# A change to a kernel

A Trainium2 kernel in Tile for eight cores. Each change is traced through the code before it is run; then its result is given, and at the end why.

## The inputs

From the reference program:

~~~python
kernel_name = 'mk_xattn_ffn_d1_seqx_r8_38d9ca'
~~~

The reference program's inputs, by name, type and shape, before any split over the cores:

~~~text
x: bfloat16 [8, 256, 256]
ctx_2048: bfloat16 [8, 1601, 256]
L0_xattn_W_fc: bfloat16 [256, 256]
L0_xattn_b_fc: bfloat16 [256]
L0_xattn_W_q: bfloat16 [256, 256]
L0_xattn_b_q: bfloat16 [256]
L0_xattn_W_k: bfloat16 [256, 256]
L0_xattn_b_k: bfloat16 [256]
L0_xattn_W_v: bfloat16 [256, 256, 1, 1]
L0_xattn_b_v: bfloat16 [256]
L0_ffn_gate_w: bfloat16 [256, 8]
L0_ffn_base_gate_up: bfloat16 [256, 1024]
L0_ffn_base_down: bfloat16 [512, 256]
L0_ffn_expert_gate_up: bfloat16 [8, 256, 1024]
L0_ffn_expert_down: bfloat16 [8, 512, 256]
~~~

## The kernel

This version passes the check below.

~~~python
import concourse.tile as tile
from concourse import bass, mybir
from concourse.masks import make_identity
F32 = mybir.dt.float32
BF = mybir.dt.bfloat16
FH = mybir.dt.float16
I32 = mybir.dt.int32
ACT = mybir.ActivationFunctionType
OP = mybir.AluOpType
AX = mybir.AxisListType
P = 128
NK = 1601
NT = 13
NP = NT * P
CH = [(0, 3), (3, 7), (7, 11), (11, 13)]
NSUB = 384
H = 16
DG = 16
E = 8
MARGIN = 65.0
CORES = ("core_a", "core_b", "hbm")
def input_shard_spec():
    return {"x": (CORES, None, None), "ctx_2048": (CORES, None, None)}
def ktile(j):
    return (j * P, min(P, NK - j * P))
class Kern:
    def __init__(self, tc, ins, outs):
        self.tc, self.nc, self.ins, self.out = tc, tc.nc, ins, outs[0]
    def load(self):
        nc, ins, sb = self.nc, self.ins, self.const
        x, ctx = ins["x"], ins["ctx_2048"]
        row = lambda n: ins[n][:].rearrange("(o f) -> o f", o=1)
        def rows(n, eng, part=1):
            t = sb.tile([part, 256], BF, name=n)
            eng.dma_start(out=t[:], in_=row(n) if part == 1 else row(n).broadcast_to([part, 256]))
            return t
        def w2(n, eng):
            w = sb.tile([P, 2, 256], BF, name=n)
            src = ins["L0_xattn_" + n]
            src = src[:, :, 0, 0] if n == "W_v" else src[:, :]
            eng.dma_start(out=w[:], in_=src.rearrange("(t p) f -> p t f", p=P))
            return w
        self.c, self.w = [], {}
        for a, (j0, j1) in enumerate(CH):
            self.c.append(sb.tile([P, j1 - j0, 256], BF, name=f"c{a}"))
        self.x = sb.tile([P, 2, 256], BF, name="x_sb")
        def cload(a):
            j0, j1 = CH[a]
            full = min(j1 * P, NK) // P - j0
            nc.sync.dma_start(out=self.c[a][:, 0:full, :], in_=ctx[0, j0 * P : (j0 + full) * P].rearrange("(j p) f -> p j f", p=P))
            if (j0 + full) < j1:
                nc.sync.dma_start(out=self.c[a][: NK - (j0 + full) * P, full, :], in_=ctx[0, (j0 + full) * P : NK])
        cload(0)
        self.w["W_fc"] = w2("W_fc", nc.scalar)
        nc.scalar.dma_start(out=self.x[:], in_=x[0].rearrange("(t p) f -> p t f", p=P))
        self.bfr = rows("L0_xattn_b_fc", nc.gpsimd)
        self.bkr = rows("L0_xattn_b_k", nc.gpsimd)
        self.bqr = rows("L0_xattn_b_q", nc.gpsimd)
        self.w["W_k"] = w2("W_k", nc.sync)
        self.w["W_q"] = w2("W_q", nc.scalar)
        cload(1)
        cload(2)
        cload(3)
        self.w["W_v"] = w2("W_v", nc.sync)
        self.bfb = sb.tile([P, 256], BF, name="bfb")
        nc.sync.dma_start(out=self.bfb[:], in_=row("L0_xattn_b_fc").broadcast_to([P, 256]))
        self.bvb = rows("L0_xattn_b_v", nc.sync, P)
        self.gw = sb.tile([64, 4, E], BF, name="gw")
        nc.sync.dma_start(out=self.gw[:], in_=ins["L0_ffn_gate_w"][:, :].rearrange("(c p) e -> p c e", p=64))
        self.wgu, self.wd = [], []
        for e in range(E + 1):
            gu = ins["L0_ffn_base_gate_up"][:, :] if e == 0 else ins["L0_ffn_expert_gate_up"][e - 1]
            dn = ins["L0_ffn_base_down"][:, :] if e == 0 else ins["L0_ffn_expert_down"][e - 1]
            a = sb.tile([P, 4, 512], BF, name=f"wgu{e}")
            for half in range(2):
                nc.sync.dma_start(out=a[64 * half : 64 * half + 64], in_=gu[:, 512 * half : 512 * half + 512].rearrange("(c p) f -> p c f", p=64))
            b = sb.tile([P, 4, 256], BF, name=f"wd{e}")
            nc.sync.dma_start(out=b[:], in_=dn.rearrange("(c p) f -> p c f", p=P))
            self.wgu.append(a)
            self.wd.append(b)
    def consts(self):
        nc, sb = self.nc, self.const
        self.idb = sb.tile([P, P], BF, name="idb")
        make_identity(nc, self.idb[:])
        self.idh = sb.tile([P, P], FH, name="idh")
        nc.gpsimd.tensor_copy(out=self.idh[:], in_=self.idb[:])
        self.one = sb.tile([1, 1], BF, name="one")
        nc.vector.memset(self.one[:], 1.0)
        self.wqT = sb.tile([P, 2, H, 32], BF, name="wqT")
        self.wkT = sb.tile([P, 2, H, 32], BF, name="wkT")
        nc.vector.memzero(self.wkT[:])
        nc.gpsimd.memzero(self.wqT[:])
        self.pm = sb.tile([P, 2], F32, name="pm")
        nc.vector.memset(self.pm[:], 0.0)
        for j in range(4):
            nc.vector.memset(self.pm[32 * j : 32 * j + 32, j % 2 : j % 2 + 1], 0.25)
        self.bpad = sb.tile([1, 2, H, 32], BF, name="bpad")
        nc.vector.memzero(self.bpad[:])
        nc.vector.memset(self.bpad[:, 0, :, 16:17], 1.0)
        self.Mp = sb.tile([P, 2, 4, 320], FH, name="Mp")
        nc.gpsimd.memzero(self.Mp[:])
        self.V = [sb.tile([P, H, 17], FH, name=f"V{j}") for j in range(NT)]
        nc.gpsimd.memset(self.V[NT - 1][:], 0.0)
        for j in range(NT):
            n = min(P, NK - j * P)
            nc.gpsimd.memset(self.V[j][:n, :, 16:17], 1.0)
        self.kT = [sb.tile([P, NP], FH, name=f"kT{g}") for g in range(4)]
        for g in range(4):
            nc.gpsimd.memset(self.kT[g][:, NK:NP], 0.0)
    def wtrans(self, n, dst, padded, eng):
        nc = self.nc
        ps = self.p1.tile([P, 2, 256], BF, name="p1")
        for ic in range(2):
            for oc in range(2):
                nc.tensor.transpose(ps[:, ic, oc * P : (oc + 1) * P], self.w[n][:, oc, ic * P : (ic + 1) * P], self.idb[:])
        if padded:
            o, i = dst[:].rearrange("p c h d -> p (c h) d")[:, :, 0:16], ps[:].rearrange("p c (h d) -> p (c h) d", d=16)
        else:
            o, i = dst[:], ps[:]
        if eng == "v":
            nc.vector.tensor_copy(out=o, in_=i)
        else:
            nc.scalar.copy(o, i)
    def biascols(self):
        nc, sb = self.nc, self.const
        for k, r in ((0, self.bkr), (1, self.bqr)):
            nc.gpsimd.tensor_copy(out=self.bpad[:, k, :, 0:16], in_=r[:].rearrange("p (h d) -> p h d", d=16))
        ps = self.p1.tile([P, 10], F32, name="p1")
        for oc in range(2):
            nc.tensor.matmul(ps[:, 8 + oc : 9 + oc], lhsT=self.bfr[:, oc * P : (oc + 1) * P], rhs=self.one[:], start=True, stop=True)
        for k in range(2):
            for g in range(4):
                nc.tensor.matmul(ps[:, k * 4 + g : k * 4 + g + 1], lhsT=self.bpad[:, k, g * 4 : g * 4 + 4, :].rearrange("p h d -> p (h d)"), rhs=self.one[:], start=True, stop=True)
        self.bc = sb.tile([P, 10], F32, name="bc")
        nc.vector.tensor_copy(out=self.bc[:], in_=ps[:])
    def rsqrt(self, v, nm):
        nc, sb = self.nc, self.small
        y = sb.tile([P, 1], F32, name=nm + "y")
        t = sb.tile([P, 1], F32, name=nm + "t")
        nc.vector.tensor_single_scalar(out=t[:].bitcast(I32), in_=v.bitcast(I32), scalar=1, op=OP.logical_shift_right)
        nc.vector.tensor_scalar(out=y[:].bitcast(I32), in0=t[:].bitcast(I32), scalar1=-1.0, scalar2=1597463007.0, op0=OP.mult, op1=OP.add)
        for _ in range(3):
            nc.vector.scalar_tensor_tensor(out=t[:], in0=y[:], scalar=v, in1=y[:], op0=OP.mult, op1=OP.mult)
            nc.vector.tensor_scalar(out=t[:], in0=t[:], scalar1=-0.5, scalar2=1.5, op0=OP.mult, op1=OP.add)
            nc.vector.tensor_mul(out=y[:], in0=y[:], in1=t[:])
        return y
    def stats(self, src, nm):
        nc, sb = self.nc, self.small
        mv = sb.tile([P, 2], F32, name=nm + "mv")
        st = sb.tile([P, 6], F32, name=nm + "st")
        nc.vector.bn_stats(out=st[:], in_=src)
        nc.vector.bn_aggr(out=mv[:], in_=st[:])
        nc.vector.tensor_scalar(out=mv[:, 1:2], in0=mv[:, 1:2], scalar1=1e-5, scalar2=None, op0=OP.add)
        return mv
    def query(self):
        nc, sb = self.nc, self.const
        r = sb.tile([P, 2, 256], FH, name="r")
        mvs = [self.stats(self.x[:, t, :], f"l1{t}") for t in range(2)]
        sd = self.small.tile([P, 2], F32, name="sd")
        for t in range(2):
            nc.scalar.activation(sd[:, t : t + 1], mvs[t][:, 1:2], ACT.Sqrt)
        nc.vector.reciprocal(out=sd[:], in_=sd[:])
        for t in range(2):
            nc.vector.tensor_scalar(out=r[:, t, :], in0=self.x[:, t, :], scalar1=mvs[t][:, 0:1], scalar2=sd[:, t : t + 1], op0=OP.subtract, op1=OP.mult)
        ps = self.p1.tile([P, 2, 256], FH, name="p1")
        for c in range(2):
            for t in range(2):
                nc.tensor.transpose(ps[:, c, t * P : (t + 1) * P], r[:, t, c * P : (c + 1) * P], self.idh[:])
        rT = sb.tile([P, 2, 256], FH, name="rT")
        nc.vector.tensor_copy(out=rT[:], in_=ps[:])
        refT = sb.tile([P, 2, 256], FH, name="refT")
        for oc in range(2):
            ps = self.p1.tile([P, 256], F32, name="p1")
            for ic in range(2):
                nc.tensor.matmul(ps[:], lhsT=self.wfT[:, ic, oc * P : (oc + 1) * P], rhs=rT[:, ic, :], start=ic == 0, stop=ic == 1)
            nc.scalar.activation(refT[:, oc, :], ps[:], ACT.Relu, bias=self.bc[:, 8 + oc : 9 + oc])
        self.q0 = []
        for g in range(4):
            ps = self.p1.tile([P, 256], F32, name="p1")
            for c in range(2):
                nc.tensor.matmul(ps[:], lhsT=self.wqT[:, c, g * 4 : g * 4 + 4, :].rearrange("p h d -> p (h d)"), rhs=refT[:, c, :], start=c == 0, stop=c == 1)
            q = sb.tile([P, 2, 2, P], FH, name=f"q0{g}")
            for b in range(2):
                nc.vector.tensor_scalar(out=q[:, :, b, :], in0=ps[:].rearrange("p (t q) -> p t q", t=2), scalar1=self.bc[:, 4 + g : 5 + g], scalar2=self.pm[:, b : b + 1], op0=OP.add, op1=OP.mult)
            self.q0.append(q)
        self.rT = rT
    def residual(self):
        nc, sb = self.nc, self.const
        self.xr = []
        for t in range(2):
            ps = self.p1.tile([P, 256], F32, name="p1")
            for c in range(2):
                nc.tensor.matmul(ps[:], lhsT=self.rT[:, c, t * P : (t + 1) * P], rhs=self.wfT[:, c, :], start=c == 0, stop=c == 1)
            xb = sb.tile([P, 256], F32, name=f"xb{t}")
            nc.gpsimd.tensor_add(out=xb[:], in0=self.x[:, t, :], in1=self.bvb[:])
            xr = sb.tile([P, 256], F32, name=f"xr{t}")
            nc.vector.tensor_add(out=xr[:], in0=ps[:], in1=self.bfb[:])
            nc.vector.scalar_tensor_tensor(out=xr[:], in0=xr[:], scalar=0.0, in1=xb[:], op0=OP.max, op1=OP.add)
            self.xr.append(xr)
    def keys(self, a):
        nc, sb = self.nc, self.const
        j0, j1 = CH[a]
        k0, n = j0 * P, min(j1 * P, NK) - j0 * P
        cT = sb.tile([P, 2, 512], BF, name=f"cT{a}")
        ps = self.aff.tile([P, 2, 1024], BF, name="aff")
        for c in range(2):
            for j in range(j1 - j0):
                w = min(P, n - j * P)
                nc.tensor.transpose(ps[:, c, j * P : j * P + w], self.c[a][:w, j, c * P : (c + 1) * P], self.idb[:w, :w])
            if a > 0 or c == 0:
                nc.vector.tensor_copy(out=cT[:, c, :n], in_=ps[:, c, :n])
            else:
                nc.scalar.copy(cT[:, c, :n], ps[:, c, :n])
        sT = sb.tile([P, 2, 512], FH, name=f"supT{a}")
        ps = self.aff.tile([P, 2, 512], F32, name="aff")
        for oc in range(2):
            for ic in range(2):
                nc.tensor.matmul(ps[:, oc, :n], lhsT=self.wfT[:, ic, oc * P : (oc + 1) * P], rhs=cT[:, ic, :n], start=ic == 0, stop=ic == 1)
            if oc == 0:
                nc.scalar.activation(sT[:, oc, :n], ps[:, oc, :n], ACT.Relu, bias=self.bc[:, 8 + oc : 9 + oc])
            else:
                nc.vector.tensor_scalar(out=sT[:, oc, :n], in0=ps[:, oc, :n], scalar1=self.bc[:, 8 + oc : 9 + oc], scalar2=0.0, op0=OP.add, op1=OP.max)
        self.supT.append(sT)
        for g in range(4):
            self.kgroup(a, g, g % 2 == 0 and a < 2)
    def kgroup(self, a, g, act):
        nc = self.nc
        j0, j1 = CH[a]
        k0, n = j0 * P, min(j1 * P, NK) - j0 * P
        ps = self.p1.tile([P, 512], F32, name="p1")
        for c in range(2):
            nc.tensor.matmul(ps[:, :n], lhsT=self.wkT[:, c, g * 4 : g * 4 + 4, :].rearrange("p h d -> p (h d)"), rhs=self.supT[a][:, c, :n], start=c == 0, stop=c == 1)
        if act:
            nc.scalar.activation(self.kT[g][:, k0 : k0 + n], ps[:, :n], ACT.Identity, bias=self.bc[:, g : g + 1])
        else:
            nc.vector.tensor_scalar(out=self.kT[g][:, k0 : k0 + n], in0=ps[:, :n], scalar1=self.bc[:, g : g + 1], scalar2=None, op0=OP.add)
    def values(self, a):
        nc = self.nc
        j0, j1 = CH[a]
        for j in range(j0, j1, 2):
            ps = self.p1.tile([P, 2, 256], F32, name="p1")
            for jj in range(j, min(j + 2, j1)):
                w = min(P, NK - jj * P)
                for c in range(2):
                    nc.tensor.matmul(ps[:w, jj - j, :], lhsT=self.supT[a][:, c, (jj - j0) * P : (jj - j0) * P + w], rhs=self.wvT[:, c, :], start=c == 0, stop=c == 1)
                nc.vector.tensor_copy(out=self.V[jj][:w, :, 0:16], in_=ps[:w, jj - j, :].rearrange("p (h d) -> p h d", d=16))
    def shift(self, t, g, nsub):
        nc = self.nc
        nm = self.small.tile([P, 2, 2], F32, name="nm", bufs=4)
        for b in range(2):
            pr = [self.p1.tile([P, 512], F32, name="p1") for r in range(2)]
            for r in range(2):
                s = slice(64 * r, 64 * r + 64)
                nc.tensor.matmul(pr[r][:, :nsub], lhsT=self.q0[g][s, t, b, :], rhs=self.kT[g][s, :nsub], start=True, stop=True)
            for r in range(2):
                nc.vector.tensor_reduce(out=nm[:, b, r : r + 1], in_=pr[r][:, :nsub], axis=AX.X, op=OP.max, negate=True)
        nc.vector.tensor_scalar(out=self.Mp[:, t, g, :].rearrange("p (b x) -> p b x", b=2)[:, :, 16:128:64], in0=nm[:], scalar1=-MARGIN, scalar2=None, op0=OP.add)
        ps = self.p1.tile([P, 2, P], FH, name="p1")
        for b in range(2):
            nc.tensor.transpose(ps[:, b, :], self.Mp[:, t, g, b * P : (b + 1) * P], self.idh[:])
        qb = self.const.tile([P, 2, P], FH, name=f"qb{t}{g}")
        nc.vector.tensor_add(out=qb[:], in0=ps[:], in1=self.q0[g][:, t, :, :])
        return qb
    def scores(self, t, g, qb):
        nc = self.nc
        pt = self.work.tile([P, NT, 4, P], BF, name="pt", bufs=3)
        for j0 in range(0, NT, 2):
            nj = min(2, NT - j0)
            ps = self.aff.tile([P, 2, 2, 256], F32, name="aff")
            for j in range(j0, j0 + nj):
                for r in range(2):
                    s = slice(64 * r, 64 * r + 64)
                    nc.tensor.matmul(ps[:, r, j - j0, :], lhsT=self.kT[g][s, j * P : (j + 1) * P], rhs=qb[s].rearrange("p b q -> p (b q)"), start=True, stop=True)
            nc.scalar.activation(pt[:, j0 : j0 + nj].rearrange("p k (r b) q -> p r k (b q)", r=2), ps[:, :, :nj, :], ACT.Exp)
        return pt
    def weigh(self, t, g, pt):
        nc = self.nc
        acc = [self.p1.tile([P, 4, 17], F32, name="p1") for r in range(2)]
        for j in range(NT):
            for h in range(4):
                for r in range(2):
                    s = slice(64 * r, 64 * r + 64)
                    nc.tensor.matmul(acc[r][:, h, :], lhsT=pt[s, j, h, :], rhs=self.V[j][s, g * 4 + h, :], start=(j == 0 and h == 0), stop=(j == NT - 1), skip_group_check=True)
        rec = self.small.tile([P, 4], F32, name="rec", bufs=4)
        at = self.small.tile([P, 4, 17], F32, name="at", bufs=2)
        nc.vector.tensor_copy(out=at[:], in_=acc[0][:])
        nc.vector.tensor_add(out=at[:], in0=at[:], in1=acc[1][:])
        nc.gpsimd.tensor_copy(out=self.S[:, t, g * 4 : g * 4 + 4], in_=at[:, :, 16])
        nc.vector.reciprocal(out=rec[:], in_=at[:, :, 16])
        nc.vector.tensor_mul(out=at[:, :, 0:16], in0=at[:, :, 0:16], in1=rec[:].unsqueeze(2).to_broadcast([P, 4, 16]))
        nc.vector.tensor_add(out=self.x1[t][:, g * 64 : (g + 1) * 64].rearrange("p (h d) -> p h d", d=16), in0=at[:, :, 0:16], in1=self.xr[t][:, g * 64 : (g + 1) * 64].rearrange("p (h d) -> p h d", d=16))
    def route(self, t):
        nc, sb = self.nc, self.small
        mv = self.stats(self.x1[t][:], f"l2{t}")
        y = self.rsqrt(mv[:, 1:2], f"r2{t}")
        h = self.work.tile([P, 4, 2, 64], FH, name="h", bufs=2)
        nc.vector.tensor_scalar(out=h[:], in0=self.x1[t][:].rearrange("p (c k) -> p c k", c=4).unsqueeze(2).to_broadcast([P, 4, 2, 64]), scalar1=mv[:, 0:1], scalar2=y[:, 0:1], op0=OP.subtract, op1=OP.mult)
        ps = self.p1.tile([P, 4, P], FH, name="p1")
        for c in range(4):
            nc.tensor.transpose(ps[:, c, :], h[:, c].rearrange("p a k -> p (a k)"), self.idh[:])
        hT = self.work.tile([P, 4, P], FH, name="hT", bufs=2)
        nc.vector.tensor_copy(out=hT[:], in_=ps[:])
        ps = self.p1.tile([P, E], F32, name="p1")
        for c in range(4):
            nc.tensor.matmul(ps[:], lhsT=hT[0:64, c, :], rhs=self.gw[:, c, :], start=c == 0, stop=c == 3)
        lg = sb.tile([P, E], F32, name=f"lg{t}")
        nc.vector.tensor_copy(out=lg[:], in_=ps[:])
        m8 = sb.tile([P, 8], F32, name=f"m8{t}")
        nc.vector.max(out=m8[:], in_=lg[:])
        nm = sb.tile([P, 1], F32, name=f"nm1{t}")
        nc.vector.tensor_scalar(out=nm[:], in0=m8[:, 0:1], scalar1=-1.0, scalar2=None, op0=OP.mult)
        ex = sb.tile([P, E], F32, name=f"ex{t}")
        nc.scalar.activation(ex[:], lg[:], ACT.Exp, bias=nm[:])
        cm = sb.tile([P, E], F32, name=f"cm{t}")
        sm = sb.tile([P, 1], F32, name=f"sm{t}")
        nc.vector.scalar_tensor_tensor(out=cm[:], in0=lg[:], scalar=m8[:, 1:2], in1=ex[:], op0=OP.is_ge, op1=OP.mult, accum_out=sm[:])
        nc.vector.reciprocal(out=sm[:], in_=sm[:])
        nc.vector.tensor_scalar(out=cm[:], in0=cm[:], scalar1=sm[:, 0:1], scalar2=0.5 if t == 0 else 1.0, op0=OP.mult, op1=OP.mult)
        return hT, cm
    def expert(self, t, e, hT, cm):
        nc = self.nc
        gp = [self.p1.tile([P, 4, P], F32, name="p1") for r in range(2)]
        for i in range(4):
            for c in range(4):
                for r in range(2):
                    s = slice(64 * r, 64 * r + 64)
                    nc.tensor.matmul(gp[r][:, i, :], lhsT=self.wgu[e][s, c, i * P : (i + 1) * P], rhs=hT[s, c, :], start=c == 0, stop=c == 3)
        ac = self.work.tile([P, 4, P], BF, name="ac", bufs=2)
        if t == 0:
            th = self.work.tile([P, 4, P], BF, name="th", bufs=2)
            nc.scalar.activation(th[:], gp[0][:], ACT.Tanh, scale=0.5)
            a = self.work.tile([P, 4, P], F32, name="a", bufs=2)
            nc.vector.scalar_tensor_tensor(out=a[:], in0=th[:], scalar=1.0, in1=gp[0][:], op0=OP.add, op1=OP.mult)
        else:
            a = self.work.tile([P, 4, P], F32, name="a", bufs=2)
            nc.scalar.activation(a[:], gp[0][:], ACT.Silu)
        nc.vector.tensor_mul(out=ac[:], in0=a[:], in1=gp[1][:])
        y = [self.p1.tile([P, 256], F32, name="p1") for r in range(2)]
        for i in range(4):
            for r in range(2):
                s = slice(64 * r, 64 * r + 64)
                nc.tensor.matmul(y[r][:], lhsT=ac[s, i, :], rhs=self.wd[e][s, i, :], start=i == 0, stop=i == 3)
        sc = (0.5 if t == 0 else 1.0) if e == 0 else cm[:, e - 1 : e]
        for r in range(2):
            out = self.o[:, t, :] if e == E and r == 1 else self.x1[t][:]
            nc.vector.scalar_tensor_tensor(out=out, in0=y[r][:], scalar=sc, in1=self.x1[t][:], op0=OP.mult, op1=OP.add)
    def run(self):
        tc, nc = self.tc, self.nc
        from contextlib import ExitStack
        with ExitStack() as es:
            self.const = es.enter_context(tc.sbuf_pool(name="const", bufs=1))
            self.work = es.enter_context(tc.sbuf_pool(name="work", bufs=2))
            self.small = es.enter_context(tc.sbuf_pool(name="small", bufs=2))
            self.aff = es.enter_context(tc.psum_pool(name="aff", bufs=2))
            self.p1 = es.enter_context(tc.psum_pool(name="p1", bufs=4))
            self.load()
            self.consts()
            sb = self.const
            self.wfT = sb.tile([P, 2, 256], BF, name="wfT")
            self.wvT = sb.tile([P, 2, 256], BF, name="wvT")
            self.S = sb.tile([P, 2, H], F32, name="S")
            self.x1 = [sb.tile([P, 256], F32, name=f"x1{t}") for t in range(2)]
            self.o = sb.tile([P, 2, 256], BF, name="o")
            self.supT = []
            self.wtrans("W_fc", self.wfT, False, "v")
            self.wtrans("W_k", self.wkT, True, "v")
            self.biascols()
            self.keys(0)
            self.wtrans("W_q", self.wqT, True, "s")
            self.query()
            steps = [(t, g) for t in range(2) for g in range(4)]
            qb = {(0, 0): self.shift(0, 0, NSUB)}
            for a in range(1, 4):
                self.keys(a)
            pts = {}
            pts[0, 0] = self.scores(0, 0, qb[0, 0])
            self.wtrans("W_v", self.wvT, False, "v")
            qb[0, 1] = self.shift(0, 1, NSUB)
            for a in range(4):
                self.values(a)
            self.residual()
            experts = []
            for i, (t, g) in enumerate(steps):
                if i + 1 < len(steps):
                    pts[steps[i + 1]] = self.scores(*steps[i + 1], qb[steps[i + 1]])
                    if i + 2 < len(steps):
                        qb[steps[i + 2]] = self.shift(*steps[i + 2], NSUB)
                self.weigh(t, g, pts[t, g])
                if g == 3:
                    hT, cm = self.route(t)
                    for e in range(E + 1):
                        self.expert(t, e, hT, cm)
            every = sb.tile([P, 8, 512], BF, name="every")
            with tc.collective(replica_groups=[list(range(8))], shared_outs=[every[:]], sems=1) as cc:
                (recv,) = cc.sems
                cc.remote_dma_broadcast_einops(every[:], self.o[:].rearrange("p t f -> p (t f)"), remote_sem=recv, repeat="R p f -> S p R f")
                cc.wait_inc(recv, 16, acquire=[every[:]])
            nc.sync.dma_start(out=self.out[:, :, :].rearrange("r (t p) f -> p r t f", p=P), in_=every[:].rearrange("p r (t f) -> p r t f", t=2))
def kernel(tc, ins, outs):
    Kern(tc, ins, outs).run()
~~~

## The check

Each version is built for the chip and then run in the instruction-level simulator with its race detector on. The run must end, and the outputs must be finite and agree with the reference within bounds. A version can fail by a data race, a semaphore race, a deadlock, NaN or inf, wrong values, a read of memory that it has not written, or a refusal by the build. The simulator fills memory that was never written with NaN and refuses most reads of bytes that still belong to an earlier tile. Tile gives a tile its slot at its first write; tiles of one tag take their slots in the order in which the code first writes them, while other ready work may be reordered; a deadlock over slots is found when the kernel is built. The race detector takes semaphore waits and drains, with what follows from them, as order. Queue order serves between TensorE's matmuls and transposes, except in the row-tile case below; on another engine it does not order a compute instruction's write after an earlier compute instruction's read, whatever the distance. It also counts as data races, when nothing orders them, two engines on one PSUM bank and 32-partition quadrant, reads included; two matmuls from different row tiles of one tiling mode into one bank and quadrant; and two Pool instructions in which different Q7 cores both read or both write the same 16 partitions, the cores being counted from each operand's start partition. A wait on an engine's compute instruction covers its earlier compute instructions. Most reads of SBUF or PSUM bytes last written under another tensor's name are refused, padding included.

## Change 1, to the kernel above

~~~diff
--- before.py
+++ after.py
@@ -26,6 +26,17 @@
 class Kern:
     def __init__(self, tc, ins, outs):
         self.tc, self.nc, self.ins, self.out = tc, tc.nc, ins, outs[0]
+    def bank(self, shape, dt):
+        n = self.turn[self.tick % len(self.turn)]
+        self.tick += 1
+        return self.ps[n].tile(shape, dt, name=n)
+    def warm(self, n):
+        nc = self.nc
+        z = self.const.tile([P, 512], BF, name="zeros")
+        nc.vector.memset(z[:], 0.0)
+        ps = self.bank([P, 512], F32)
+        for _ in range(n):
+            nc.tensor.matmul(ps[:], lhsT=z[:, 0:P], rhs=z[:], start=True, stop=True)
     def load(self):
         nc, ins, sb = self.nc, self.ins, self.const
         x, ctx = ins["x"], ins["ctx_2048"]
@@ -109,7 +120,7 @@
             nc.gpsimd.memset(self.kT[g][:, NK:NP], 0.0)
     def wtrans(self, n, dst, padded, eng):
         nc = self.nc
-        ps = self.p1.tile([P, 2, 256], BF, name="p1")
+        ps = self.bank([P, 2, 256], BF)
         for ic in range(2):
             for oc in range(2):
                 nc.tensor.transpose(ps[:, ic, oc * P : (oc + 1) * P], self.w[n][:, oc, ic * P : (ic + 1) * P], self.idb[:])
@@ -125,7 +136,7 @@
         nc, sb = self.nc, self.const
         for k, r in ((0, self.bkr), (1, self.bqr)):
             nc.gpsimd.tensor_copy(out=self.bpad[:, k, :, 0:16], in_=r[:].rearrange("p (h d) -> p h d", d=16))
-        ps = self.p1.tile([P, 10], F32, name="p1")
+        ps = self.bank([P, 10], F32)
         for oc in range(2):
             nc.tensor.matmul(ps[:, 8 + oc : 9 + oc], lhsT=self.bfr[:, oc * P : (oc + 1) * P], rhs=self.one[:], start=True, stop=True)
         for k in range(2):
@@ -162,7 +173,7 @@
         nc.vector.reciprocal(out=sd[:], in_=sd[:])
         for t in range(2):
             nc.vector.tensor_scalar(out=r[:, t, :], in0=self.x[:, t, :], scalar1=mvs[t][:, 0:1], scalar2=sd[:, t : t + 1], op0=OP.subtract, op1=OP.mult)
-        ps = self.p1.tile([P, 2, 256], FH, name="p1")
+        ps = self.bank([P, 2, 256], FH)
         for c in range(2):
             for t in range(2):
                 nc.tensor.transpose(ps[:, c, t * P : (t + 1) * P], r[:, t, c * P : (c + 1) * P], self.idh[:])
@@ -170,25 +181,28 @@
         nc.vector.tensor_copy(out=rT[:], in_=ps[:])
         refT = sb.tile([P, 2, 256], FH, name="refT")
         for oc in range(2):
-            ps = self.p1.tile([P, 256], F32, name="p1")
+            ps = self.bank([P, 256], F32)
             for ic in range(2):
                 nc.tensor.matmul(ps[:], lhsT=self.wfT[:, ic, oc * P : (oc + 1) * P], rhs=rT[:, ic, :], start=ic == 0, stop=ic == 1)
             nc.scalar.activation(refT[:, oc, :], ps[:], ACT.Relu, bias=self.bc[:, 8 + oc : 9 + oc])
-        self.q0 = []
-        for g in range(4):
-            ps = self.p1.tile([P, 256], F32, name="p1")
-            for c in range(2):
-                nc.tensor.matmul(ps[:], lhsT=self.wqT[:, c, g * 4 : g * 4 + 4, :].rearrange("p h d -> p (h d)"), rhs=refT[:, c, :], start=c == 0, stop=c == 1)
-            q = sb.tile([P, 2, 2, P], FH, name=f"q0{g}")
-            for b in range(2):
-                nc.vector.tensor_scalar(out=q[:, :, b, :], in0=ps[:].rearrange("p (t q) -> p t q", t=2), scalar1=self.bc[:, 4 + g : 5 + g], scalar2=self.pm[:, b : b + 1], op0=OP.add, op1=OP.mult)
-            self.q0.append(q)
-        self.rT = rT
+        self.rT, self.refT = rT, refT
+    def qgroup(self, g):
+        nc = self.nc
+        ps = self.bank([P, 256], F32)
+        for c in range(2):
+            nc.tensor.matmul(ps[:], lhsT=self.wqT[:, c, g * 4 : g * 4 + 4, :].rearrange("p h d -> p (h d)"), rhs=self.refT[:, c, :], start=c == 0, stop=c == 1)
+        qs = self.small.tile([P, 256], FH, name="qs")
+        nc.vector.tensor_scalar(out=qs[:], in0=ps[:], scalar1=self.bc[:, 4 + g : 5 + g], scalar2=None, op0=OP.add)
+        q = self.const.tile([P, 2, 2, P], FH, name=f"q0{g}")
+        for b in range(2):
+            eng = nc.vector if g == 0 else nc.gpsimd
+            eng.tensor_scalar(out=q[:, :, b, :], in0=qs[:].rearrange("p (t q) -> p t q", t=2), scalar1=self.pm[:, b : b + 1], scalar2=None, op0=OP.mult)
+        self.q0.append(q)
     def residual(self):
         nc, sb = self.nc, self.const
         self.xr = []
         for t in range(2):
-            ps = self.p1.tile([P, 256], F32, name="p1")
+            ps = self.bank([P, 256], F32)
             for c in range(2):
                 nc.tensor.matmul(ps[:], lhsT=self.rT[:, c, t * P : (t + 1) * P], rhs=self.wfT[:, c, :], start=c == 0, stop=c == 1)
             xb = sb.tile([P, 256], F32, name=f"xb{t}")
@@ -197,37 +211,30 @@
             nc.vector.tensor_add(out=xr[:], in0=ps[:], in1=self.bfb[:])
             nc.vector.scalar_tensor_tensor(out=xr[:], in0=xr[:], scalar=0.0, in1=xb[:], op0=OP.max, op1=OP.add)
             self.xr.append(xr)
-    def keys(self, a):
+    def sup(self, a):
         nc, sb = self.nc, self.const
         j0, j1 = CH[a]
-        k0, n = j0 * P, min(j1 * P, NK) - j0 * P
+        n = min(j1 * P, NK) - j0 * P
         cT = sb.tile([P, 2, 512], BF, name=f"cT{a}")
-        ps = self.aff.tile([P, 2, 1024], BF, name="aff")
-        for c in range(2):
-            for j in range(j1 - j0):
-                w = min(P, n - j * P)
+        ps = self.bank([P, 2, 512], BF)
+        for j in range(j1 - j0):
+            w = min(P, n - j * P)
+            for c in range(2):
                 nc.tensor.transpose(ps[:, c, j * P : j * P + w], self.c[a][:w, j, c * P : (c + 1) * P], self.idb[:w, :w])
-            if a > 0 or c == 0:
-                nc.vector.tensor_copy(out=cT[:, c, :n], in_=ps[:, c, :n])
-            else:
-                nc.scalar.copy(cT[:, c, :n], ps[:, c, :n])
+        nc.vector.tensor_copy(out=cT[:, :, :n], in_=ps[:, :, :n])
         sT = sb.tile([P, 2, 512], FH, name=f"supT{a}")
-        ps = self.aff.tile([P, 2, 512], F32, name="aff")
+        ps = self.ps["aff"].tile([P, 2, 512], F32, name="aff")
         for oc in range(2):
             for ic in range(2):
                 nc.tensor.matmul(ps[:, oc, :n], lhsT=self.wfT[:, ic, oc * P : (oc + 1) * P], rhs=cT[:, ic, :n], start=ic == 0, stop=ic == 1)
-            if oc == 0:
-                nc.scalar.activation(sT[:, oc, :n], ps[:, oc, :n], ACT.Relu, bias=self.bc[:, 8 + oc : 9 + oc])
-            else:
-                nc.vector.tensor_scalar(out=sT[:, oc, :n], in0=ps[:, oc, :n], scalar1=self.bc[:, 8 + oc : 9 + oc], scalar2=0.0, op0=OP.add, op1=OP.max)
+        nc.scalar.activation(sT[:, 0, :n], ps[:, 0, :n], ACT.Relu, bias=self.bc[:, 8:9])
+        nc.vector.tensor_scalar(out=sT[:, 1, :n], in0=ps[:, 1, :n], scalar1=self.bc[:, 9:10], scalar2=0.0, op0=OP.add, op1=OP.max)
         self.supT.append(sT)
-        for g in range(4):
-            self.kgroup(a, g, g % 2 == 0 and a < 2)
-    def kgroup(self, a, g, act):
+    def kgroup(self, a, g, act=False):
         nc = self.nc
         j0, j1 = CH[a]
         k0, n = j0 * P, min(j1 * P, NK) - j0 * P
-        ps = self.p1.tile([P, 512], F32, name="p1")
+        ps = self.bank([P, 512], F32)
         for c in range(2):
             nc.tensor.matmul(ps[:, :n], lhsT=self.wkT[:, c, g * 4 : g * 4 + 4, :].rearrange("p h d -> p (h d)"), rhs=self.supT[a][:, c, :n], start=c == 0, stop=c == 1)
         if act:
@@ -238,44 +245,48 @@
         nc = self.nc
         j0, j1 = CH[a]
         for j in range(j0, j1, 2):
-            ps = self.p1.tile([P, 2, 256], F32, name="p1")
-            for jj in range(j, min(j + 2, j1)):
+            ps = self.bank([P, 2, 256], F32)
+            js = range(j, min(j + 2, j1))
+            for jj in js:
                 w = min(P, NK - jj * P)
                 for c in range(2):
                     nc.tensor.matmul(ps[:w, jj - j, :], lhsT=self.supT[a][:, c, (jj - j0) * P : (jj - j0) * P + w], rhs=self.wvT[:, c, :], start=c == 0, stop=c == 1)
+            for jj in js:
+                w = min(P, NK - jj * P)
                 nc.vector.tensor_copy(out=self.V[jj][:w, :, 0:16], in_=ps[:w, jj - j, :].rearrange("p (h d) -> p h d", d=16))
     def shift(self, t, g, nsub):
         nc = self.nc
         nm = self.small.tile([P, 2, 2], F32, name="nm", bufs=4)
         for b in range(2):
-            pr = [self.p1.tile([P, 512], F32, name="p1") for r in range(2)]
+            pr = [self.bank([P, 512], F32) for r in range(2)]
             for r in range(2):
                 s = slice(64 * r, 64 * r + 64)
                 nc.tensor.matmul(pr[r][:, :nsub], lhsT=self.q0[g][s, t, b, :], rhs=self.kT[g][s, :nsub], start=True, stop=True)
             for r in range(2):
                 nc.vector.tensor_reduce(out=nm[:, b, r : r + 1], in_=pr[r][:, :nsub], axis=AX.X, op=OP.max, negate=True)
         nc.vector.tensor_scalar(out=self.Mp[:, t, g, :].rearrange("p (b x) -> p b x", b=2)[:, :, 16:128:64], in0=nm[:], scalar1=-MARGIN, scalar2=None, op0=OP.add)
-        ps = self.p1.tile([P, 2, P], FH, name="p1")
+        ps = self.bank([P, 2, P], FH)
         for b in range(2):
             nc.tensor.transpose(ps[:, b, :], self.Mp[:, t, g, b * P : (b + 1) * P], self.idh[:])
         qb = self.const.tile([P, 2, P], FH, name=f"qb{t}{g}")
         nc.vector.tensor_add(out=qb[:], in0=ps[:], in1=self.q0[g][:, t, :, :])
-        return qb
-    def scores(self, t, g, qb):
-        nc = self.nc
-        pt = self.work.tile([P, NT, 4, P], BF, name="pt", bufs=3)
-        for j0 in range(0, NT, 2):
-            nj = min(2, NT - j0)
-            ps = self.aff.tile([P, 2, 2, 256], F32, name="aff")
-            for j in range(j0, j0 + nj):
-                for r in range(2):
-                    s = slice(64 * r, 64 * r + 64)
-                    nc.tensor.matmul(ps[:, r, j - j0, :], lhsT=self.kT[g][s, j * P : (j + 1) * P], rhs=qb[s].rearrange("p b q -> p (b q)"), start=True, stop=True)
-            nc.scalar.activation(pt[:, j0 : j0 + nj].rearrange("p k (r b) q -> p r k (b q)", r=2), ps[:, :, :nj, :], ACT.Exp)
-        return pt
-    def weigh(self, t, g, pt):
-        nc = self.nc
-        acc = [self.p1.tile([P, 4, 17], F32, name="p1") for r in range(2)]
+        self.qb[t, g] = qb
+    def unit(self, t, g, j0):
+        nc = self.nc
+        if j0 == 0:
+            self.pt[t, g] = self.work.tile([P, NT, 4, P], BF, name="pt", bufs=3)
+        pt, qb = self.pt[t, g], self.qb[t, g]
+        nj = min(2, NT - j0)
+        ps = self.ps["aff"].tile([P, 2, 2, 256], F32, name="aff")
+        for j in range(j0, j0 + nj):
+            for r in range(2):
+                s = slice(64 * r, 64 * r + 64)
+                nc.tensor.matmul(ps[:, r, j - j0, :], lhsT=self.kT[g][s, j * P : (j + 1) * P], rhs=qb[s].rearrange("p b q -> p (b q)"), start=True, stop=True)
+        nc.scalar.activation(pt[:, j0 : j0 + nj].rearrange("p k (r b) q -> p r k (b q)", r=2), ps[:, :, :nj, :], ACT.Exp)
+    def weigh(self, t, g):
+        nc = self.nc
+        pt = self.pt[t, g]
+        acc = [self.ps[f"a{r}"].tile([P, 4, 17], F32, name=f"a{r}") for r in range(2)]
         for j in range(NT):
             for h in range(4):
                 for r in range(2):
@@ -289,20 +300,23 @@
         nc.vector.reciprocal(out=rec[:], in_=at[:, :, 16])
         nc.vector.tensor_mul(out=at[:, :, 0:16], in0=at[:, :, 0:16], in1=rec[:].unsqueeze(2).to_broadcast([P, 4, 16]))
         nc.vector.tensor_add(out=self.x1[t][:, g * 64 : (g + 1) * 64].rearrange("p (h d) -> p h d", d=16), in0=at[:, :, 0:16], in1=self.xr[t][:, g * 64 : (g + 1) * 64].rearrange("p (h d) -> p h d", d=16))
-    def route(self, t):
-        nc, sb = self.nc, self.small
+    def norm2(self, t):
+        nc = self.nc
         mv = self.stats(self.x1[t][:], f"l2{t}")
         y = self.rsqrt(mv[:, 1:2], f"r2{t}")
         h = self.work.tile([P, 4, 2, 64], FH, name="h", bufs=2)
         nc.vector.tensor_scalar(out=h[:], in0=self.x1[t][:].rearrange("p (c k) -> p c k", c=4).unsqueeze(2).to_broadcast([P, 4, 2, 64]), scalar1=mv[:, 0:1], scalar2=y[:, 0:1], op0=OP.subtract, op1=OP.mult)
-        ps = self.p1.tile([P, 4, P], FH, name="p1")
+        ps = self.ps["ga"].tile([P, 4, P], FH, name="ga")
         for c in range(4):
             nc.tensor.transpose(ps[:, c, :], h[:, c].rearrange("p a k -> p (a k)"), self.idh[:])
         hT = self.work.tile([P, 4, P], FH, name="hT", bufs=2)
         nc.vector.tensor_copy(out=hT[:], in_=ps[:])
-        ps = self.p1.tile([P, E], F32, name="p1")
+        self.hT[t] = hT
+    def route(self, t):
+        nc, sb = self.nc, self.small
+        ps = self.ps["a0"].tile([P, E], F32, name="a0")
         for c in range(4):
-            nc.tensor.matmul(ps[:], lhsT=hT[0:64, c, :], rhs=self.gw[:, c, :], start=c == 0, stop=c == 3)
+            nc.tensor.matmul(ps[:], lhsT=self.hT[t][0:64, c, :], rhs=self.gw[:, c, :], start=c == 0, stop=c == 3)
         lg = sb.tile([P, E], F32, name=f"lg{t}")
         nc.vector.tensor_copy(out=lg[:], in_=ps[:])
         m8 = sb.tile([P, 8], F32, name=f"m8{t}")
@@ -315,35 +329,53 @@
         sm = sb.tile([P, 1], F32, name=f"sm{t}")
         nc.vector.scalar_tensor_tensor(out=cm[:], in0=lg[:], scalar=m8[:, 1:2], in1=ex[:], op0=OP.is_ge, op1=OP.mult, accum_out=sm[:])
         nc.vector.reciprocal(out=sm[:], in_=sm[:])
-        nc.vector.tensor_scalar(out=cm[:], in0=cm[:], scalar1=sm[:, 0:1], scalar2=0.5 if t == 0 else 1.0, op0=OP.mult, op1=OP.mult)
-        return hT, cm
-    def expert(self, t, e, hT, cm):
-        nc = self.nc
-        gp = [self.p1.tile([P, 4, P], F32, name="p1") for r in range(2)]
+        nc.vector.tensor_scalar(out=cm[:], in0=cm[:], scalar1=sm[:, 0:1], scalar2=0.5, op0=OP.mult, op1=OP.mult)
+        self.cm[t] = cm
+    def gateup(self, t, e):
+        nc = self.nc
+        if t == 1 and e % 3 != 0:
+            pp = self.ps["aff"].tile([P, 2, 4, P], F32, name="aff")
+            gp, up = pp[:, 0], pp[:, 1]
+        else:
+            gp, up = self.ps["ga"].tile([P, 4, P], F32, name="ga")[:], self.ps["up"].tile([P, 4, P], F32, name="up")[:]
+        pr = (gp, up)
+        hT = self.hT[t]
         for i in range(4):
             for c in range(4):
                 for r in range(2):
                     s = slice(64 * r, 64 * r + 64)
-                    nc.tensor.matmul(gp[r][:, i, :], lhsT=self.wgu[e][s, c, i * P : (i + 1) * P], rhs=hT[s, c, :], start=c == 0, stop=c == 3)
-        ac = self.work.tile([P, 4, P], BF, name="ac", bufs=2)
+                    nc.tensor.matmul(pr[r][:, i, :], lhsT=self.wgu[e][s, c, i * P : (i + 1) * P], rhs=hT[s, c, :], start=c == 0, stop=c == 3)
+        th = self.work.tile([P, 4, P], FH, name="th", bufs=3)
+        us = self.work.tile([P, 4, P], BF, name="us", bufs=3)
+        a = self.work.tile([P, 4, P], BF, name="a", bufs=3)
+        ac = self.work.tile([P, 4, P], BF, name="ac", bufs=3)
+        nc.scalar.activation(th[:], gp, ACT.Tanh, scale=0.5)
         if t == 0:
-            th = self.work.tile([P, 4, P], BF, name="th", bufs=2)
-            nc.scalar.activation(th[:], gp[0][:], ACT.Tanh, scale=0.5)
-            a = self.work.tile([P, 4, P], F32, name="a", bufs=2)
-            nc.vector.scalar_tensor_tensor(out=a[:], in0=th[:], scalar=1.0, in1=gp[0][:], op0=OP.add, op1=OP.mult)
+            nc.vector.tensor_copy(out=us[:], in_=up)
         else:
-            a = self.work.tile([P, 4, P], F32, name="a", bufs=2)
-            nc.scalar.activation(a[:], gp[0][:], ACT.Silu)
-        nc.vector.tensor_mul(out=ac[:], in0=a[:], in1=gp[1][:])
-        y = [self.p1.tile([P, 256], F32, name="p1") for r in range(2)]
+            nc.scalar.copy(us[:], up)
+        nc.vector.scalar_tensor_tensor(out=a[:], in0=th[:], scalar=1.0, in1=gp, op0=OP.add, op1=OP.mult)
+        (nc.gpsimd if t == 0 else nc.vector).tensor_mul(out=ac[:], in0=a[:], in1=us[:])
+        self.ac[t, e] = ac
+    def down(self, t, e):
+        nc = self.nc
+        y = [self.ps[f"a{r}"].tile([P, 256], F32, name=f"a{r}") for r in range(2)]
         for i in range(4):
             for r in range(2):
                 s = slice(64 * r, 64 * r + 64)
-                nc.tensor.matmul(y[r][:], lhsT=ac[s, i, :], rhs=self.wd[e][s, i, :], start=i == 0, stop=i == 3)
-        sc = (0.5 if t == 0 else 1.0) if e == 0 else cm[:, e - 1 : e]
+                nc.tensor.matmul(y[r][:], lhsT=self.ac[t, e][s, i, :], rhs=self.wd[e][s, i, :], start=i == 0, stop=i == 3)
+        sc = 0.5 if e == 0 else self.cm[t][:, e - 1 : e]
         for r in range(2):
             out = self.o[:, t, :] if e == E and r == 1 else self.x1[t][:]
             nc.vector.scalar_tensor_tensor(out=out, in0=y[r][:], scalar=sc, in1=self.x1[t][:], op0=OP.mult, op1=OP.add)
+    def ffn(self, t):
+        yield lambda: self.norm2(t)
+        yield lambda: self.gateup(t, 0)
+        yield lambda: self.route(t)
+        for e in range(1, E + 1):
+            yield lambda e=e: self.gateup(t, e)
+            yield lambda e=e: self.down(t, e - 1)
+        yield lambda: self.down(t, E)
     def run(self):
         tc, nc = self.tc, self.nc
         from contextlib import ExitStack
@@ -351,8 +383,9 @@
             self.const = es.enter_context(tc.sbuf_pool(name="const", bufs=1))
             self.work = es.enter_context(tc.sbuf_pool(name="work", bufs=2))
             self.small = es.enter_context(tc.sbuf_pool(name="small", bufs=2))
-            self.aff = es.enter_context(tc.psum_pool(name="aff", bufs=2))
-            self.p1 = es.enter_context(tc.psum_pool(name="p1", bufs=4))
+            self.ps = {n: es.enter_context(tc.psum_pool(name=n, bufs=2 if n == "aff" else 1)) for n in ("aff", "ga", "up", "a0", "a1")}
+            self.turn, self.tick = ("ga", "up", "a0", "a1"), 0
+            self.warm(7)
             self.load()
             self.consts()
             sb = self.const
@@ -361,35 +394,66 @@
             self.S = sb.tile([P, 2, H], F32, name="S")
             self.x1 = [sb.tile([P, 256], F32, name=f"x1{t}") for t in range(2)]
             self.o = sb.tile([P, 2, 256], BF, name="o")
-            self.supT = []
+            self.supT, self.q0 = [], []
+            self.qb, self.pt, self.hT, self.cm, self.ac = {}, {}, {}, {}, {}
             self.wtrans("W_fc", self.wfT, False, "v")
             self.wtrans("W_k", self.wkT, True, "v")
             self.biascols()
-            self.keys(0)
+            self.sup(0)
+            self.kgroup(0, 0, True)
             self.wtrans("W_q", self.wqT, True, "s")
             self.query()
+            self.qgroup(0)
+            self.shift(0, 0, NSUB)
+            self.sup(1)
+            self.kgroup(1, 0, True)
+            for j in (0, 2, 4):
+                self.unit(0, 0, j)
+            for a in (2, 3):
+                self.sup(a)
+                self.kgroup(a, 0)
+            for j in (6, 8, 10, 12):
+                self.unit(0, 0, j)
+            self.kgroup(0, 1)
+            self.qgroup(1)
+            self.shift(0, 1, NSUB)
+            for a in (1, 2, 3):
+                self.kgroup(a, 1)
+            self.turn = ("ga", "up")
+            self.wtrans("W_v", self.wvT, False, "v")
+            self.residual()
             steps = [(t, g) for t in range(2) for g in range(4)]
-            qb = {(0, 0): self.shift(0, 0, NSUB)}
-            for a in range(1, 4):
-                self.keys(a)
-            pts = {}
-            pts[0, 0] = self.scores(0, 0, qb[0, 0])
-            self.wtrans("W_v", self.wvT, False, "v")
-            qb[0, 1] = self.shift(0, 1, NSUB)
-            for a in range(4):
-                self.values(a)
-            self.residual()
-            experts = []
-            for i, (t, g) in enumerate(steps):
-                if i + 1 < len(steps):
-                    pts[steps[i + 1]] = self.scores(*steps[i + 1], qb[steps[i + 1]])
-                    if i + 2 < len(steps):
-                        qb[steps[i + 2]] = self.shift(*steps[i + 2], NSUB)
-                self.weigh(t, g, pts[t, g])
-                if g == 3:
-                    hT, cm = self.route(t)
-                    for e in range(E + 1):
-                        self.expert(t, e, hT, cm)
+            side = {i: [] for i in range(9)}
+            side[1] += [lambda a=a: self.values(a) for a in range(4)]
+            side[1] += [lambda a=a: self.kgroup(a, 2) for a in range(1)] + [lambda: self.qgroup(2), lambda: self.shift(0, 2, NSUB)] + [lambda a=a: self.kgroup(a, 2) for a in range(1, 4)]
+            side[2] += [lambda a=a: self.kgroup(a, 3) for a in range(1)] + [lambda: self.qgroup(3), lambda: self.shift(0, 3, NSUB)] + [lambda a=a: self.kgroup(a, 3) for a in range(1, 4)]
+            side[2] += [lambda: self.shift(1, 0, NSUB), lambda: self.shift(1, 1, NSUB)]
+            side[3] += [lambda: self.shift(1, 2, NSUB), lambda: self.shift(1, 3, NSUB)]
+            f0 = list(self.ffn(0))
+            for i in range(1, 9):
+                if i == 4:
+                    side[4] = f0[:3]
+                if i > 4:
+                    side[i] = f0[3 + (i - 5) * 6 : 3 + (i - 4) * 6]
+                if i == 8:
+                    side[8] = f0[21:]
+                todo = list(side[i])
+                slots = list(range(0, NT, 2)) if i < 8 else [None]
+                for k, j in enumerate(slots):
+                    if j is not None:
+                        self.unit(*steps[i], j)
+                    if k == min(1, len(slots) - 1) and i > 1:
+                        self.weigh(*steps[i - 1])
+                    if i == 4 and k <= 1:
+                        continue
+                    n = -(-len(todo) // (len(slots) - k))
+                    for f in todo[:n]:
+                        f()
+                    todo = todo[n:]
+                    if i == 1 and k == 3:
+                        self.weigh(*steps[0])
+            for f in self.ffn(1):
+                f()
             every = sb.tile([P, 8, 512], BF, name="every")
             with tc.collective(replica_groups=[list(range(8))], shared_outs=[every[:]], sems=1) as cc:
                 (recv,) = cc.sems
~~~

### Trace

1. Hunks in order.
 - `bank`, `warm`: rotating PSUM helper; `zeros` [128,512] BF; seven matmuls into one bank.
 - `wtrans`, `biascols`, `query`, `residual`: `p1` tiles become `bank` tiles.
 - `qgroup`: split from `query`; new `qs` FH, multiplies on vector or gpsimd.
 - `sup`: `keys` without its `kgroup` calls; transpose tile becomes [128,2,512] BF; ACT half-copy removed.
 - `values`: copies moved after both matmul groups. `shift`: bank tiles, stores `self.qb`.
 - `unit`: `scores` cut per key pair. `weigh`: tags `a0`, `a1`.
 - `norm2`/`route`: `ga` and `a0`. `gateup`/`down`/`ffn`: new tags, tanh for both t, BF intermediates.
 - `run`: pools and new order.

2. PSUM space. `aff` has bufs=2 of 4096 bytes, 8192; `ga`, `up`, `a0`, `a1` have one 2048-byte bank each, another 8192. The sum is 16384 bytes, exactly the 16 KiB per partition. The largest `bank` tile is [P,512] F32 or [P,2,512] BF, 2048 bytes. It fits.

3. `warm`. `nc.vector.memset(z[:], 0.0)` writes all of `zeros` before the matmuls read it. The output takes `ga` (tick 0) and is never read. Could the next writer of that bank race? Ticks run: `W_fc` up, `W_k` a0, biascols a1, then `sup(0)` transposes in `ga`. Both users span K=128, the same row tile, and the PSUM page says matmul writes land in issue order. No row-tile change occurs, so nothing is left unordered.

4. `qgroup`. `qs` = ps + bias in FH, all 256 columns written, then two multiplies by `pm[:, b]` (0.25 or 0). Scaling by 0.25 loses nothing in the normal range, so q equals the earlier value closely. For g>0 gpsimd reads `qs`, `pm` and writes `q`: all SBUF, none PSUM, all from partition 0, so each Q7 core keeps its own partitions. `qs` has two slots for four tiles; the third waits for release. `self.q0` is appended in order g=0..3.

5. `sup`. For a=3, k0=1408 and n=193; j=0 has w=128, j=1 has w=65. Both c halves now share one bank: c=0 in bytes 0..1023, c=1 in 1024..2047. Does the odd 65 spill? The Trainium skill's PSUM page says an odd-count 2-byte transpose zeroes the following half-word; that is element 193 of the same half, outside `[:, :, :n]` and below the c=1 half. K=65 and K=128 both need the full row tile. The vector copy reads exactly written elements. The `aff` tile keeps one oc per bank, ACT reading one and vector the other.

6. `values`. Two groups in one bank, jj and jj+1. The second `start` clears the bank's bits, but the first group has already issued its c=1 matmul, and data remains. The last tile copies `[:65]`, which the matmul wrote. It is sound.

7. Order of keys and scores. `shift(0,0)` reads `kT[0][:, :384]`, written by `kgroup(0,0)` (tiles 0..2). Units j=0,2,4 read tiles 0..5; `kgroup(1,0)` reaches tile 6. Units 6..12 come after a=2,3; columns 1601..1663 come from the gpsimd memset. For g=1, `kgroup(0,1)`, `qgroup(1)`, `shift`, then a=1..3 precede the loop.

8. Loop by hand. i=1: ten items in seven slots give 2,2,2,1,1,1,1: values(0..3) by k=1; `kgroup(0,2)`, `qgroup(2)` at k=2; `shift(0,2)` at k=3, then `weigh(0,0)` with all V and `xr` written; a=1..3 after. i=2: eight items give 2,1,1,1,1,1,1; g=3 keys, then shifts (1,0), (1,1). i=3: two shifts. i=4: k=0,1 skip, `weigh(0,3)` at k=1, then norm2, gateup(0,0), route at k=2,3,4. `f0` has 3+16+1=20 entries: i=5 takes 3..8, i=6 9..14, i=7 15..19, i=8 none. i=8 has one slot and `min(1, 0)`=0, so `weigh(1,3)` runs. Every step is weighed once and no FFN item is lost.

9. Slots and deadlock. `pt` has three slots: (0,3) at i=3 reuses (0,0), weighed in i=1. Could single-bank tags form a cycle? In `shift`, pr takes two neighbouring turns, which differ for a turn of 4 or 2; the transposed tile comes after the reduces. Each helper opens and finishes its own PSUM tiles before the next helper's, so a tile waits only on earlier program work. `ac` is live across one extra gateup, two tiles in three slots. The cycle does not form.

10. Row tiles. `unit` puts r in its own bank (2×256×4=2048 bytes); `weigh` and `down` use `a0`/`a1`; `gateup` uses `ga`/`up`, or `pp[:,0]` and `pp[:,1]`, one bank each. A reused slot waits for the former tile's vector or ACT reader, which itself followed the PE writes. For t=1 the `aff` units are all issued earlier and released by Exp.

11. `gateup` collisions. ACT reads gp for tanh while vector copies `up`, different banks. The later vector read of gp takes `th` as input, so it follows ACT. For t=1 ACT reads both itself, in sequence. gpsimd multiplies SBUF `a` and `us` only. The scalar_tensor_tensor has one PSUM input.

12. Arithmetic. a=(tanh(g/2)+1)·g = 2·silu(g); `cm` carries 0.5 for both t, and e=0 uses 0.5. Scale agrees. Does BF for `a` and `us` matter? It adds two roundings of at most about 0.4 percent each on an FFN term whose weights, `ac` and final output are already BF. This is the one numeric loosening; the bounds are not printed.

13. `ffn` data. `route` writes `cm[t]` before down(0); `hT[t]` comes from norm2, after the last weigh of that t. The down for e=8, r=1 writes `o[:, t]` before the collective, for t=0 in i=7 and t=1 in the final loop. `x1` updates stay on vector after norm2 has read it, under Tile's tracking.

14. SBUF. Growth is `zeros` 1 KiB, `qs` 1 KiB, and gateup tiles 12 KiB against 8 KiB before. `pt` at 39936 bytes and the expert weights at 55296 are unchanged, and with the rest the sum stays under about 208 KiB.

15. Weighing. No certain fault was found. The riskiest new access is the interleaved sharing of the single banks `a0`/`a1` among weigh, route and down; each helper's vector reads of its own tile close it. A remaining doubt is the BF rounding in `gateup` and gpsimd's tensor_scalar. The forecast is a pass.

Verdict before the run: it passes the check (chance of passing: 85 in 100).

### Result

The version passed the check.

## Why change 1 passed

A near version read memory that it had not written, or went out of bounds:

~~~text
concourse.bass_interp.WorkerFailure: Worker process crashed during simulation: 1 (exit code 1), 2 (exit code 1), 3 (exit code 1), 4 (exit code 1), 5 (exit code 1), 6 (exit code 1), 7 (exit code 1), 8 (exit code 1)
Worker 1 raised RuntimeError: Attempt to read data for sbuf tensor V7_235 (id: 55) accessed memory that's partially uninitialized
(The other workers' errors are in this exception's `raised`, and on stderr.)
~~~

From that version to this one:

~~~diff
--- before.py
+++ after.py
@@ -443,5 +443,5 @@
                     if j is not None:
                         self.unit(*steps[i], j)
-                    if k == min(1, len(slots) - 1):
+                    if k == min(1, len(slots) - 1) and i > 1:
                         self.weigh(*steps[i - 1])
                     if i == 4 and k <= 1:
@@ -451,4 +451,6 @@
                         f()
                     todo = todo[n:]
+                    if i == 1 and k == 3:
+                        self.weigh(*steps[0])
             for f in self.ffn(1):
                 f()
~~~

The easiest break is the order of `values` and the first `weigh`. `weigh(0, 0)` reads all thirteen `V[j]`, but `consts` writes only column 16 of them, plus a zero fill of `V[12]`; columns 0 to 15 come from `values`, now queued as the first four of ten items in `side[1]`.

By `n = -(-len(todo) // (len(slots) - k))` the items run 2, 2, 2, 1, 1, 1, 1. `values(0)` and `values(1)` run at k=0 and fill tiles 0 to 6; `values(2)` and `values(3)` run at k=1 and fill tiles 7 to 12.

In the near version the unguarded condition called `weigh(*steps[0])` at i=1, k=1, ahead of that slot's items. Tile 7 then held only its column of ones. The message names `V7_235` as "partially uninitialized", which fits the first tile of `CH[2] = (7, 11)`.

Here `and i > 1` removes that early call, and `if i == 1 and k == 3: self.weigh(*steps[0])` stands after the items of k=3, when all four `values` are written. From the code: Tile orders a read after the writes that precede it in the program, so no dependency can supply a write that comes later. The near version on a chip: not run.

The trace in hindsight. The forecast was right. Step 8 decided it: its run of 2, 2, 2, 1, 1, 1, 1 puts "values(0..3) by k=1" and `weigh(0,0)` after k=3, "with all V and `xr` written". That is the ordering whose lack stopped the near version.

Step 12 is false in "This is the one numeric loosening": for t=1 the F32 result of `ACT.Silu` also gives way to a tanh stored in the FH tile `th`. The pass settles the doubts over bf16 rounding in `gateup` and the gpsimd `tensor_scalar` for this check's inputs. No step rested on left-out lines.

To carry over. When producers move into a work list spread over loop slots, run the slot arithmetic and check that every producer is issued before the first consumer placed in that loop, including whether the consumer comes before or after its slot's items.
